# A change to a kernel

A Trainium2 kernel in Tile for eight cores. Each change is traced through the code before it is run; then its result is given, and at the end why.

## The inputs

From the reference program:

~~~python
kernel_name = 'mk_hybrid_d1_jaxref_r8_3efc69'
~~~

The reference program's inputs, by name, type and shape, before any split over the cores:

~~~text
L0_attn_a_x: bfloat16 [16, 256, 128]
L0_attn_a_Wq: bfloat16 [128, 128]
L0_attn_a_bq: bfloat16 [128]
L0_attn_a_Wk: bfloat16 [128, 128]
L0_attn_a_bk: bfloat16 [128]
L0_attn_a_Wv: bfloat16 [128, 128]
L0_attn_a_bv: bfloat16 [128]
L0_attn_a_Wo: bfloat16 [128, 128]
L0_attn_a_bo: bfloat16 [128]
L0_attn_a_nrope_freq: bfloat16 [1]
L0_attn_b_attn_w: bfloat16 [384, 128]
L0_attn_b_attn_b: bfloat16 [384]
L0_attn_b_out_w: bfloat16 [128, 128]
L0_attn_b_out_b: bfloat16 [128]
L0_ffn_w1_w: bfloat16 [512, 128]
L0_ffn_w1_s: bfloat16 [512]
L0_ffn_w2_w: bfloat16 [512, 128]
L0_ffn_w2_s: bfloat16 [512]
L0_ffn_h1_w: bfloat16 [512, 512]
L0_ffn_h1_s: bfloat16 [512]
L0_ffn_h2_w: bfloat16 [512, 512]
L0_ffn_h2_s: bfloat16 [512]
L0_ffn_w3_w: bfloat16 [128, 512]
L0_ffn_w3_s: bfloat16 [128]
~~~

## The kernel

This version passes the check below.

~~~python
import contextlib
import math
import numpy as np
import concourse.bass as bass
import concourse.tile as tile
from concourse import mybir
F32 = mybir.dt.float32
BF = mybir.dt.bfloat16
ACTF = mybir.ActivationFunctionType
ALU = mybir.AluOpType
PI = math.pi
EPS = 1e-5
BASE_FREQ = 10000.0
MIN_L = 1.0 - 17 / 100.0
SDT_L = (BASE_FREQ - MIN_L * BASE_FREQ) * 2.0
ROPE_SCALE = 2.0 * PI / 255.0
SET_EXP = "natural_log_exp_and_others"
SET_SILU = "silu_and_others"
SET_GELU = "gelu_and_others"
def input_shard_spec():
    return {"L0_attn_a_x": (("core_a", "core_b", "hbm"), None, None)}
def _consts():
    p = np.arange(128)
    d = p % 64
    spatial = d >= 32
    j = (d - 32) % 16
    c = np.zeros((128, 2), np.float32)
    c[:, 0] = np.where(spatial, -j / 16.0, 0.0)
    c[:, 1] = np.where(spatial, ROPE_SCALE, 0.0)
    return c
def kernel(tc: tile.TileContext, ins: dict, outs: list) -> None:
    nc = tc.nc
    out = outs[0][:, :, :]
    PE, ACT, DVE, POOL = nc.tensor, nc.scalar, nc.vector, nc.gpsimd
    g = lambda n: ins["L0_" + n][tuple(slice(None) for _ in ins["L0_" + n].shape)]
    with contextlib.ExitStack() as es:
        cp = es.enter_context(tc.sbuf_pool(name="cp", bufs=1))
        wk = es.enter_context(tc.sbuf_pool(name="wk", bufs=2))
        pS = es.enter_context(tc.psum_pool(name="pS", bufs=4))
        pF = es.enter_context(tc.psum_pool(name="pF", bufs=3))
        pM = es.enter_context(tc.psum_pool(name="pM", bufs=1))
        def S_t(shape, dt=F32):
            return pS.tile(shape, dt, tag="S", name="psS")
        def F_t(shape, dt=F32):
            return pF.tile(shape, dt, tag="F", name="psF")
        Mb = pM.tile([128, 2, 256], F32, tag="M", name="psM")
        mc = [0]
        def M_t(shape, dt=F32):
            mc[0] += 1
            t = Mb[:, mc[0] % 2]
            if dt != F32:
                t = t.bitcast(dt)
            n = math.prod(shape[1:])
            t = t[0 : shape[0], 0:n]
            return t if len(shape) == 2 else t.rearrange("p (a b) -> p a b", b=shape[-1])
        last_act = [None]
        def chain(bi):
            if last_act[0] is not None:
                tc.add_manual_dep(
                    bi.ins, last_act[0],
                    mybir.DependencyInfo(mybir.DependencyClass.NoSync, mybir.DependencyReason.DATA),
                    reason="activation table order",
                )
            last_act[0] = bi.ins.name
            return bi
        act = lambda *a, **k: chain(ACT.activation(*a, **k))
        table = lambda n: chain(ACT.preload_act_table_set(n))
        table(SET_SILU)
        ident = cp.tile([128, 128], BF, name="ident")
        m01 = cp.tile([128, 128], BF, name="m01")
        ones = cp.tile([128, 512], BF, name="ones")
        bpi = cp.tile([128, 2], F32, name="bpi")
        eps = cp.tile([128, 1], F32, name="eps")
        nhalf = cp.tile([128, 2], F32, name="nhalf")
        wrot = cp.tile([128, 2, 128], BF, name="wrot")
        zb = cp.tile([128, 4, 128], BF, name="zb")
        zo = cp.tile([128, 2, 128], BF, name="zo")
        zq = cp.tile([128, 5, 128], BF, name="zq")
        wqm = cp.tile([128, 4, 128], BF, name="wqm")
        tio = cp.tile([128, 2, 128], F32, name="tio")
        DVE.memset(ones[:, 0:128], 1.0)
        DVE.memset(ones[:, 128:512], 1.0)
        DVE.memset(zb[:], 0.0)
        POOL.affine_select(ident[:], ones[:, 0:128], pattern=[[1, 128]], compare_op=ALU.is_equal, fill=0.0, base=0, channel_multiplier=-1)
        DVE.memset(bpi[:, 0:1], -PI / 2)
        DVE.memset(bpi[:, 1:2], -PI / 4)
        DVE.memset(eps[:], EPS)
        DVE.memset(nhalf[:], -0.5)
        DVE.memset(wrot[:], 0.0)
        DVE.memset(zo[:], 0.0)
        POOL.iota(tio[:], pattern=[[1, 2], [2, 128]], base=0, channel_multiplier=0, allow_small_or_imprecise_dtypes=True)
        warm = F_t([128, 512])
        for _ in range(8):
            PE.matmul(warm[:], ones[:, 0:128], ones[:], start=True, stop=True)
        frq = cp.tile([128, 1], BF, name="frq")
        cst = cp.tile([128, 2], F32, name="cst")
        ctab = nc.inline_tensor(_consts(), name="ctab")
        xin = cp.tile([128, 2, 2, 128], BF, name="xin")
        wa = cp.tile([128, 4, 128], BF, name="wa")
        rows = cp.tile([1, 8, 128], BF, name="rows")
        srow = cp.tile([1, 17, 128], BF, name="srow")
        raw = {}
        for n, ot, idim in [("w1", 4, 128), ("w2", 4, 128), ("h1", 4, 512), ("h2", 4, 512), ("w3", 1, 512)]:
            raw[n] = cp.tile([128, ot, idim], BF, name="raw_" + n)
        rawb = cp.tile([128, 4, 128], BF, name="rawb")
        SC = {"w1": 0, "w2": 4, "h1": 8, "h2": 12, "w3": 16}
        def sdma(eng, n):
            nt = 1 if n == "w3" else 4
            eng.dma_start(
                out=srow[:, SC[n] : SC[n] + nt].rearrange("o t p -> o (t p)"), in_=g(f"ffn_{n}_s")[:].unsqueeze(0)
            )
        fdma = lambda n: nc.sync.dma_start(out=raw[n][:], in_=g(f"ffn_{n}_w").rearrange("(t p) i -> p t i", p=128))
        wdma = lambda i, n: nc.sync.dma_start(out=wa[:, i], in_=g("attn_a_" + n)[:, :])
        rdma = lambda dst, n: POOL.dma_start(out=dst, in_=g(n)[:].unsqueeze(0))
        xv = g("attn_a_x").rearrange("b (p j) e -> b p j e", j=2)
        nc.sync.dma_start(out=frq[:], in_=g("attn_a_nrope_freq")[:].partition_broadcast(128))
        nc.sync.dma_start(out=xin[:, 0], in_=xv[0])
        nc.sync.dma_start(out=cst[:], in_=ctab[:, :])
        nc.sync.dma_start(out=xin[:, 1], in_=xv[1])
        rdma(zb[0:1, 0], "attn_a_bq")
        rdma(zb[0:1, 1], "attn_a_bk")
        wdma(0, "Wq")
        wdma(1, "Wk")
        sdma(nc.sync, "w1")
        fdma("w1")
        sdma(nc.sync, "w2")
        wdma(2, "Wv")
        fdma("w2")
        sdma(nc.sync, "h1")
        fdma("h1")
        wdma(3, "Wo")
        sdma(nc.sync, "h2")
        fdma("h2")
        sdma(nc.sync, "w3")
        fdma("w3")
        def late_loads():
            nc.sync.dma_start(out=rows[0:1, 2], in_=g("attn_a_bv")[:].unsqueeze(0))
            nc.sync.dma_start(out=rows[0:1, 3], in_=g("attn_a_bo")[:].unsqueeze(0))
            aw = g("attn_b_attn_w").rearrange("(h c d) i -> c h d i", c=3, d=8)
            for c in range(3):
                nc.sync.dma_start(out=rawb[:, c], in_=aw[c])
            nc.sync.dma_start(out=rawb[:, 3], in_=g("attn_b_out_w")[:, :])
            ab = g("attn_b_attn_b").rearrange("(o h c d) -> o c h d", o=1, c=3, d=8)
            for c in range(3):
                nc.sync.dma_start(out=rows[:, 5 + c].rearrange("o (h d) -> o h d", d=8), in_=ab[:, c])
            nc.sync.dma_start(out=rows[:, 4], in_=g("attn_b_out_b")[:].unsqueeze(0))
        def ln_stats(X, on_act):
            st = wk.tile([128, 2, 6], F32, name="st")
            mv = wk.tile([128, 2, 2], F32, name="mv")
            rs = wk.tile([128, 2], F32, name="rs")
            for j in range(2):
                DVE.bn_stats(st[:, j], X[:, j])
            for j in range(2):
                DVE.bn_aggr(mv[:, j], st[:, j])
            if on_act:
                act(rs[:], mv[:, :, 1], ACTF.Ln, bias=eps[:])
                act(rs[:], rs[:], ACTF.Exp, scale=-0.5)
            else:
                DVE.tensor_scalar(rs[:], mv[:, :, 1], EPS, None, op0=ALU.add)
                POOL.tensor_tensor(rs[:], rs[:], nhalf[:], op=ALU.pow)
            return mv, rs
        def ln_norm(X, mv, rs, natural=False):
            xn = wk.tile([128, 2, 128], BF, name="xn")
            tp = M_t([128, 2, 128], BF)
            for j in range(2):
                DVE.tensor_scalar(xn[:, j], X[:, j], mv[:, j, 0:1], rs[:, j : j + 1], op0=ALU.subtract, op1=ALU.mult)
                PE.transpose(tp[:, j], xn[:, j], ident[:])
            xT = wk.tile([128, 2, 128], BF, name="xT")
            if natural:
                DVE.tensor_copy(xT[:].rearrange("p a b -> p (a b)").rearrange("p (t j) -> p j t", j=2), tp[:])
            else:
                DVE.tensor_copy(xT[:], tp[:])
            return xT[:].rearrange("p a b -> p (a b)")
        T = {}
        scol = cp.tile([128, 17], BF, name="scol")
        evs = [0]
        def evac(n, i, dst, src):
            if n in ("w1", "w3") or n in ("h1", "h2") and i % 2 == 0:
                ACT.copy(dst, src)
            else:
                DVE.tensor_copy(dst, src)
        def scale_cols(ns):
            ps = S_t([128, 17])
            a, z = SC[ns[0]], SC[ns[-1]] + (1 if ns[-1] == "w3" else 4)
            for i in range(a, z):
                PE.matmul(ps[:, i : i + 1], srow[0:1, i], ones[0:1, 0:1], start=True, stop=True)
            DVE.tensor_copy(scol[:, a:z], ps[:, a:z])
        dgs = {}
        def diag(n, ot):
            dg = dgs[n] = cp.tile([128, ot, 128], BF, name="dg_" + n)
            POOL.affine_select(
                dg[:], scol[:, SC[n] : SC[n] + ot].unsqueeze(2).to_broadcast([128, ot, 128]),
                pattern=[[0, ot], [1, 128]], compare_op=ALU.is_equal, fill=0.0, base=0, channel_multiplier=-1,
            )
            return dg
        def prep(n, ot, itiles, part=None):
            dst = T[n] if n in T else None
            if dst is None:
                dst = T[n] = cp.tile([128, itiles, ot * 128], BF, name="T_" + n)
            dg = dgs[n] if n in dgs else diag(n, ot)
            if ot == 4:
                for i in range(itiles) if part is None else part:
                    ps = S_t([128, ot, 128])
                    for o in range(ot):
                        PE.matmul(ps[:, o], raw[n][:, o, i * 128 : (i + 1) * 128], dg[:, o], start=True, stop=True)
                    evac(n, i, dst[:, i], ps[:].rearrange("p t o -> p (t o)"))
            else:
                ps = S_t([128, itiles, 128])
                for i in range(itiles):
                    PE.matmul(ps[:, i], raw[n][:, 0, i * 128 : (i + 1) * 128], dg[:, 0], start=True, stop=True)
                evac(n, 0, dst[:], ps[:])
        Tb = cp.tile([128, 4, 128], BF, name="T_b")
        bcol = cp.tile([128, 8], BF, name="bcol")
        def bias_a():
            ps = S_t([128, 8])
            for i in (2, 3):
                PE.matmul(ps[:, i : i + 1], rows[0:1, i], ones[0:1, 0:1], start=True, stop=True)
            DVE.tensor_copy(bcol[:, 2:4], ps[:, 2:4])
            pr = S_t([1, 128])
            PE.matmul(pr[:], bcol[:, 2:3], wa[:, 3], start=True, stop=False)
            PE.matmul(pr[:], bcol[:, 3:4], ident[:], start=False, stop=True)
            DVE.tensor_copy(zo[0:1, 0], pr[:])
        def split_heads(dst, src):
            d = dst.rearrange("p i (g k d) -> p i g k d", k=4, d=8)
            s = src.rearrange("p (g k d) -> p g k d", k=4, d=8)
            for i in range(4):
                POOL.tensor_copy(d[:, i, :, i], s[:, :, i])
        def prep_b():
            tc.keep_in_program_order(POOL.memset(wqm[:], 0.0))
            POOL.memset(zq[:], 0.0)
            split_heads(zq[0:1, 0:4], rows[0:1, 5])
            POOL.tensor_copy(zq[0:1, 4], rows[0:1, 6])
            ps = S_t([128, 4, 128], BF)
            for c in range(4):
                PE.transpose(ps[:, c], rawb[:, c], ident[:])
            DVE.tensor_copy(Tb[:], ps[:])
            split_heads(wqm[:], Tb[:, 0])
            ps = S_t([128, 2])
            for i, r in ((0, 7), (1, 4)):
                PE.matmul(ps[:, i : i + 1], rows[0:1, r], ones[0:1, 0:1], start=True, stop=True)
            DVE.tensor_copy(bcol[:, 4:6], ps[:])
            pr = S_t([1, 128])
            PE.matmul(pr[:], bcol[:, 4:5], Tb[:, 3], start=True, stop=False)
            PE.matmul(pr[:], bcol[:, 5:6], ident[:], start=False, stop=True)
            DVE.tensor_copy(zo[0:1, 1], pr[:])
        sg = cp.tile([128, 4], F32, name="sg")
        s2 = cp.tile([128, 256], F32, name="s2")
        s4 = cp.tile([128, 256], F32, name="s4")
        c2 = cp.tile([128, 256], F32, name="c2")
        c4 = cp.tile([128, 256], F32, name="c4")
        CS = cp.tile([128, 2, 256], BF, name="CS")
        tv = tio[:].rearrange("p a b -> p (a b)")
        X0 = [xin[:, b] for b in range(2)]
        def rot(eng, dst, src):
            v = dst.rearrange("p i (h s d) -> p (i h) s d", h=2, s=4)
            s = src.rearrange("p i (h s d) -> p (i h) s d", h=2, s=4)
            eng.tensor_scalar(v[:, :, 2], s[:, :, 3], -1.0, None, op0=ALU.mult)
            eng.tensor_copy(v[:, :, 3], s[:, :, 2])
        def out_proj(oT, W, z, X, natural):
            ps = M_t([128, 2, 128])
            ov = oT.rearrange("p (t j) -> p j t", j=2) if natural else oT.rearrange("p (j t) -> p j t", j=2)
            for j in range(2):
                PE.matmul(ps[:, j], ones[:, 0:128], z, start=True, stop=False)
                PE.matmul(ps[:, j], ov[:, j], W, start=False, stop=True)
            X1 = wk.tile([128, 2, 128], F32, name="X1", bufs=6)
            DVE.tensor_tensor(X1[:], ps[:], X[:], op=ALU.add)
            return X1
        class AttnA:
            def __init__(self, b, X, xT):
                self.b, self.X, self.xT = b, X, xT
                self.pool = S_t if b else F_t
                self.ev, self.r = [], []
            def qk(self):
                for i in range(2):
                    ps = self.pool([128, 2, 256])
                    for r, w in ((0, wa), (1, wrot)):
                        PE.matmul(ps[:, r], zb[:, 2 * r + i], ones[:, 0:256], start=True, stop=False)
                        PE.matmul(ps[:, r], w[:, i], self.xT, start=False, stop=True)
                    ev = wk.tile([128, 2, 256], BF, name=f"ev{i}")
                    chain(ACT.copy(ev[:], ps[:]))
                    self.ev.append(ev)
            def v(self):
                pv = self.pool([128, 2, 2, 64])
                for kt in range(2):
                    PE.matmul(
                        pv[:, kt].rearrange("p h d -> p (h d)"), self.xT[:, kt * 128 : (kt + 1) * 128], wa[:, 2],
                        start=True, stop=True,
                    )
                self.V = wk.tile([128, 2, 2, 65], BF, name="Va")
                POOL.memset(self.V[:, :, :, 64:65], 1.0)
                chain(ACT.copy(self.V[:, :, :, 0:64], pv[:]))
            def rope(self):
                for i in range(2):
                    ev = self.ev[i]
                    DVE.tensor_tensor(ev[:], ev[:], CS[:], op=ALU.mult)
                    r = wk.tile([128, 256], BF, name=f"qk{i}")
                    DVE.tensor_tensor(r[:], ev[:, 0], ev[:, 1], op=ALU.add)
                    self.r.append(r)
            def scores(self, h):
                q, k = self.r
                if h == 0:
                    self.P = wk.tile([128, 2, 2, 256], BF, name="Pa")
                sp = self.pool([128, 2, 256])
                sl = slice(64 * h, 64 * h + 64)
                for kt in range(2):
                    PE.matmul(sp[:, kt], k[sl, kt * 128 : (kt + 1) * 128], q[sl, :], start=True, stop=True)
                act(self.P[:, h], sp[:], ACTF.Exp, scale=0.125)
            def av(self):
                po = self.pool([128, 2, 2, 65])
                for t in range(2):
                    for h in range(2):
                        for kt in range(2):
                            PE.matmul(
                                po[:, t, h], self.P[:, h, kt, t * 128 : (t + 1) * 128], self.V[:, kt, h],
                                start=kt == 0, stop=kt == 1,
                            )
                rc = wk.tile([128, 2, 2, 1], F32, name="rca")
                DVE.reciprocal(rc[:], po[:, :, :, 64:65])
                self.o = wk.tile([128, 4, 64], BF, name="oa")
                DVE.tensor_tensor(
                    self.o[:], po[:, :, :, 0:64].rearrange("p t h d -> p (t h) d"),
                    rc[:].rearrange("p t h o -> p (t h) o").to_broadcast([128, 4, 64]), op=ALU.mult,
                )
            def tr(self):
                tp = M_t([128, 2, 128], BF)
                for t in range(2):
                    PE.transpose(tp[:, t], self.o[:, 2 * t : 2 * t + 2].rearrange("p h d -> p (h d)"), ident[:])
                self.oT = wk.tile([128, 256], BF, name="oTa")
                DVE.tensor_copy(self.oT[:], tp[:].rearrange("p t q -> p (t q)"))
            def proj(self):
                return out_proj(self.oT[:], wa[:, 3], zo[:, 0], self.X, False)
        class Ffn:
            def __init__(self, b, X, pool, last=None, tanh=False):
                self.b, self.X, self.pool, self.last, self.tanh = b, X, pool, last, tanh
                self.p1, self.p2, self.ph = [None] * 2, [None] * 2, {}
            def stats(self, on_act):
                self.st = ln_stats(self.X, on_act)
            def norm(self):
                self.xT = ln_norm(self.X, *self.st)
            def up(self, hf):
                if hf == 0:
                    self.h = wk.tile([128, 4, 256], BF, name="h0")
                for n, ll in (("w1", self.p1), ("w2", self.p2)):
                    ps = ll[hf] = self.pool([128, 2, 256])
                    for oo in range(2):
                        o = 2 * hf + oo
                        PE.matmul(ps[:, oo], T[n][:, 0, o * 128 : (o + 1) * 128], self.xT, start=True, stop=True)
            def silu(self, hf):
                hs = self.h[:, 2 * hf : 2 * hf + 2]
                p1, p2 = self.p1[hf], self.p2[hf]
                if self.tanh:
                    th = wk.tile([128, 2, 256], F32, name="th")
                    s = wk.tile([128, 2, 256], F32, name="s1")
                    act(th[:], p1[:], ACTF.Tanh, scale=0.5)
                    DVE.scalar_tensor_tensor(s[:], th[:], 1.0, p1[:], op0=ALU.add, op1=ALU.mult)
                    DVE.scalar_tensor_tensor(hs, s[:], 0.5, p2[:], op0=ALU.mult, op1=ALU.mult)
                else:
                    s = wk.tile([128, 2, 256], BF, name="s0")
                    act(s[:], p1[:], ACTF.Silu)
                    DVE.tensor_tensor(hs, s[:], p2[:], op=ALU.mult)
            def mm(self, n, o):
                if o % 2 == 0:
                    self.ph[o // 2] = self.pool([128, 2, 256])
                ps = self.ph[o // 2]
                for kt in range(4):
                    PE.matmul(ps[:, o % 2], T[n][:, kt, o * 128 : (o + 1) * 128], self.h[:, kt], start=kt == 0, stop=kt == 3)
            def gelu(self, n, hf):
                if hf == 0:
                    self.hn = wk.tile([128, 4, 256], BF, name="h_" + n)
                act(self.hn[:, 2 * hf : 2 * hf + 2], self.ph[hf][:], ACTF.Gelu)
                if hf == 1:
                    self.h = self.hn
            def w3(self):
                ps = M_t([128, 2, 128])
                for j in range(2):
                    for kt in range(4):
                        PE.matmul(ps[:, j], self.h[:, kt, j * 128 : (j + 1) * 128], T["w3"][:, kt], start=kt == 0, stop=kt == 3)
                if self.last is not None:
                    DVE.tensor_tensor(self.last, ps[:], self.X[:], op=ALU.add)
                else:
                    X1 = wk.tile([128, 2, 128], F32, name="X1", bufs=6)
                    DVE.tensor_tensor(X1[:], ps[:], self.X[:], op=ALU.add)
                    return X1
        mb = m01[:].unsqueeze(1).to_broadcast([128, 4, 128])
        class AttnB:
            def __init__(self, b, X):
                self.b, self.X = b, X
                self.cp = DVE.tensor_copy if b else ACT.copy
            def stats(self, on_act):
                self.st = ln_stats(self.X, on_act)
            def norm(self):
                self.xT = ln_norm(self.X, *self.st, True)
            def q(self, half):
                if half == 0:
                    self.qm = wk.tile([128, 4, 256], BF, name="qm")
                    self.P0 = wk.tile([128, 4, 4, 256], BF, name="P0")
                    self.P1 = wk.tile([128, 4, 4, 128], BF, name="P1")
                pq = S_t([128, 2, 256])
                for ii in range(2):
                    i = 2 * half + ii
                    PE.matmul(pq[:, ii], zq[:, i], ones[:, 0:256], start=True, stop=False)
                    PE.matmul(pq[:, ii], wqm[:, i], self.xT, start=False, stop=True)
                self.cp(self.qm[:, 2 * half : 2 * half + 2], pq[:])
            def k(self):
                self.kk = wk.tile([128, 256], BF, name="kb")
                pk = F_t([128, 256])
                PE.matmul(pk[:], zq[:, 4], ones[:, 0:256], start=True, stop=False)
                PE.matmul(pk[:], Tb[:, 1], self.xT, start=False, stop=True)
                DVE.tensor_copy(self.kk[:], pk[:])
            def v(self):
                pv = F_t([128, 2, 128])
                for kt in range(2):
                    PE.matmul(pv[:, kt], self.xT[:, kt * 128 : (kt + 1) * 128], Tb[:, 2], start=True, stop=True)
                self.V = wk.tile([128, 2, 16, 9], BF, name="Vb")
                tc.keep_in_program_order(POOL.memset(self.V[:, :, :, 8:9], 1.0))
                DVE.tensor_copy(self.V[:, :, :, 0:8], pv[:].rearrange("p t (h d) -> p t h d", d=8))
            def s(self, n):
                jp, n = divmod(n, 6)
                j = 2 * jp + n % 2
                i2 = n // 2
                sl = slice(32 * j, 32 * j + 32)
                k, qm = self.kk, self.qm
                if i2 < 2:
                    ps = S_t([128, 2, 256])
                    PE.matmul(ps[:], k[sl, 0:128], qm[sl, 2 * i2 : 2 * i2 + 2, :], start=True, stop=True)
                    act(self.P0[:, j, 2 * i2 : 2 * i2 + 2], ps[:], ACTF.Exp, scale=1.0 / math.sqrt(8.0))
                    pv0 = self.P0[:, j, 2 * i2 : 2 * i2 + 2, 0:128]
                    POOL.affine_select(pv0, pv0, pattern=[[0, 2], [1, 128]], compare_op=ALU.is_ge, fill=0.0, base=0, channel_multiplier=-1)
                else:
                    ps = S_t([128, 4, 128])
                    PE.matmul(ps[:], k[sl, 128:256], qm[sl, :, 128:256], start=True, stop=True)
                    act(self.P1[:, j], ps[:], ACTF.Exp, scale=1.0 / math.sqrt(8.0))
                    DVE.tensor_tensor(self.P1[:, j], self.P1[:, j], mb, op=ALU.mult)
            def av(self, j):
                if j == 0:
                    self.po = F_t([128, 2, 16, 9])
                po, P0, P1, V = self.po, self.P0, self.P1, self.V
                for i in range(4):
                    h = 4 * j + i
                    for t in range(2):
                        PE.matmul(po[:, t, h], P0[:, j, i, t * 128 : (t + 1) * 128], V[:, 0, h], start=True, stop=t == 0)
                        if t == 1:
                            PE.matmul(po[:, t, h], P1[:, j, i], V[:, 1, h], start=False, stop=True)
            def div(self):
                rc = wk.tile([128, 2, 16, 1], F32, name="rcb")
                DVE.reciprocal(rc[:], self.po[:, :, :, 8:9])
                self.o = wk.tile([128, 2, 16, 8], BF, name="ob")
                DVE.tensor_tensor(
                    self.o[:].rearrange("p t h d -> p (t h) d"),
                    self.po[:, :, :, 0:8].rearrange("p t h d -> p (t h) d"),
                    rc[:].rearrange("p t h o -> p (t h) o").to_broadcast([128, 32, 8]),
                    op=ALU.mult,
                )
            def tr(self):
                tp = M_t([128, 2, 128], BF)
                for t in range(2):
                    PE.transpose(tp[:, t], self.o[:, t].rearrange("p h d -> p (h d)"), ident[:])
                self.oT = wk.tile([128, 256], BF, name="oTb")
                DVE.tensor_copy(self.oT[:], tp[:].rearrange("p t q -> p (t q)"))
            def proj(self):
                return out_proj(self.oT[:], Tb[:, 3], zo[:, 1], self.X, True)
        y = cp.tile([128, 2, 256], BF, name="y")
        every = cp.tile([128, 2, 8, 256], BF, name="every")
        act(sg[:, 0:1], frq[:], ACTF.Tanh, scale=0.5)
        with tc.manual_schedule(engines={mybir.EngineType.DVE, mybir.EngineType.Pool, mybir.EngineType.PE, mybir.EngineType.Activation}):
            DVE.tensor_scalar(sg[:, 0:1], sg[:, 0:1], 0.5 * SDT_L, 0.5 * SDT_L + MIN_L * BASE_FREQ, op0=ALU.mult, op1=ALU.add)
            POOL.tensor_tensor(sg[:, 1:2], sg[:, 0:1], cst[:, 0:1], op=ALU.pow)
            lns = [ln_stats(X0[0], False)]
            DVE.tensor_scalar(sg[:, 2:3], sg[:, 1:2], cst[:, 1:2], 0.5, op0=ALU.mult, op1=ALU.mult)
            DVE.tensor_scalar(sg[:, 3:4], sg[:, 1:2], cst[:, 1:2], 0.25, op0=ALU.mult, op1=ALU.mult)
            act(s2[:], tv, ACTF.Sin, bias=bpi[:, 0:1], scale=sg[:, 2:3])
            act(s4[:], tv, ACTF.Sin, bias=bpi[:, 1:2], scale=sg[:, 3:4])
            act(c2[:], s2[:], ACTF.Square)
            act(c4[:], s4[:], ACTF.Square)
            lns.append(ln_stats(X0[1], False))
            rot(DVE, zb[0:1, 2:4], zb[0:1, 0:2])
            rot(DVE, wrot[:], wa[:, 0:2])
            A = [AttnA(0, X0[0], ln_norm(X0[0], *lns[0]))]
            A.append(AttnA(1, X0[1], ln_norm(X0[1], *lns[1])))
            A[0].qk()
            scale_cols(("w1", "w2"))
            diag("w1", 4)
            diag("w2", 4)
            DVE.tensor_scalar(CS[:, 0], c2[:], 2.0, -1.0, op0=ALU.mult, op1=ALU.add)
            DVE.tensor_scalar(c4[:], c4[:], 4.0, -2.0, op0=ALU.mult, op1=ALU.add)
            DVE.tensor_tensor(CS[:, 1], c4[:], s2[:], op=ALU.mult)
            A[1].qk()
            table(SET_EXP)
            A[0].rope()
            A[0].v()
            prep("w1", 4, 1)
            A[1].rope()
            A[1].v()
            A[0].scores(0)
            A[0].scores(1)
            prep("w2", 4, 1)
            scale_cols(("h1", "h2", "w3"))
            diag("h1", 4)
            diag("h2", 4)
            diag("w3", 1)
            late_loads()
            A[1].scores(0)
            A[1].scores(1)
            prep("h1", 4, 4, (0, 1))
            A[0].av()
            prep("h1", 4, 4, (2, 3))
            A[0].tr()
            A[1].av()
            bias_a()
            prep("h2", 4, 4, (0,))
            F0 = Ffn(0, A[0].proj(), F_t)
            A[1].tr()
            prep("h2", 4, 4, (1,))
            F0.stats(True)
            F1 = Ffn(1, A[1].proj(), S_t)
            table(SET_SILU)
            prep("h2", 4, 4, (2, 3))
            prep("w3", 1, 4)
            POOL.affine_select(m01[:], ones[:, 0:128], pattern=[[1, 128]], compare_op=ALU.is_ge, fill=0.0, base=0, channel_multiplier=-1)
        F0.norm()
        F1.stats(False)
        F0.up(0)
        F0.silu(0)
        F1.norm()
        F0.up(1)
        F0.silu(1)
        F1.up(0)
        F1.silu(0)
        F1.up(1)
        F1.silu(1)
        table(SET_GELU)
        for f in (F0, F1):
            for hf in range(2):
                f.mm("h1", 2 * hf)
                f.mm("h1", 2 * hf + 1)
                f.gelu("h1", hf)
        prep_b()
        with tc.manual_schedule(engines={mybir.EngineType.PE}):
            for f in (F0, F1):
                for hf in range(2):
                    f.mm("h2", 2 * hf)
                    f.mm("h2", 2 * hf + 1)
                    f.gelu("h2", hf)
                    if f is F1 and hf == 0:
                        B0 = AttnB(0, F0.w3())
                        B0.stats(False)
            table(SET_EXP)
            B1 = AttnB(1, F1.w3())
            B0.norm()
            B1.stats(False)
            B0.q(0)
            B0.k()
            B0.s(0)
            B0.s(1)
            B0.q(1)
            B0.s(2)
            B0.s(3)
            B0.v()
            B1.norm()
            B0.s(4)
            B0.s(5)
            B1.q(0)
            B1.k()
            B0.s(6)
            B0.s(7)
            B1.q(1)
            B0.av(0)
            B0.s(8)
            B0.s(9)
            B1.v()
            B0.av(1)
            B0.s(10)
            B0.s(11)
            B1.s(0)
            B1.s(1)
            B0.av(2)
            B1.s(2)
            B1.s(3)
            B0.av(3)
            B0.div()
            B1.s(4)
            B1.s(5)
            B0.tr()
            B1.s(6)
            B1.s(7)
            G0 = Ffn(0, B0.proj(), F_t, y[:, 0].rearrange("p (j e) -> p j e", j=2))
            G0.stats(False)
            B1.av(0)
            B1.s(8)
            B1.s(9)
            B1.av(1)
            B1.s(10)
            B1.s(11)
            table(SET_SILU)
            G0.norm()
            B1.av(2)
            G0.up(0)
            B1.av(3)
            B1.div()
            G0.up(1)
            B1.tr()
            G0.silu(0)
            G0.silu(1)
            table(SET_GELU)
            G1 = Ffn(1, B1.proj(), S_t, y[:, 1].rearrange("p (j e) -> p j e", j=2), True)
            G1.stats(False)
            G0.mm("h1", 0)
            G0.mm("h1", 1)
            G0.gelu("h1", 0)
            G0.mm("h1", 2)
            G1.norm()
            G0.mm("h1", 3)
            G0.gelu("h1", 1)
            G1.up(0)
            G1.silu(0)
            G1.up(1)
            G1.silu(1)
            for o in range(4):
                G0.mm("h2", o)
                if o % 2:
                    G0.gelu("h2", o // 2)
            for o in range(4):
                G1.mm("h1", o)
                if o % 2:
                    G1.gelu("h1", o // 2)
            G0.w3()
            for o in range(4):
                G1.mm("h2", o)
                if o % 2:
                    G1.gelu("h2", o // 2)
            G1.w3()
        ov = out.rearrange("(r b) (p j) e -> p b r (j e)", b=2, j=2)
        with tc.collective(replica_groups=[list(range(8))], shared_outs=[every[:]], sems=2) as cc:
            for b in range(2):
                inc = cc.remote_dma_broadcast_einops(every[:, b], y[:, b], remote_sem=cc.sems[b], repeat="R p f -> S p R f")
                cc.wait_inc(cc.sems[b], inc, acquire=[every[:, b]])
        for b in range(2):
            nc.sync.dma_start(out=ov[:, b], in_=every[:, b])
~~~

## The check

Each version is built for the chip and then run in the instruction-level simulator with its race detector on. The run must end, and the outputs must be finite and agree with the reference within bounds. A version can fail by a data race, a semaphore race, a deadlock, NaN or inf, wrong values, a read of memory that it has not written, or a refusal by the build. The simulator fills memory that was never written with NaN and refuses most reads of bytes that still belong to an earlier tile. Tile gives a tile its slot at its first write; tiles of one tag take their slots in the order in which the code first writes them, while other ready work may be reordered; a deadlock over slots is found when the kernel is built.

## Change 1, to the kernel above

~~~diff
--- before.py
+++ after.py
@@ -18,7 +18,12 @@
 SET_SILU = "silu_and_others"
 SET_GELU = "gelu_and_others"
 def input_shard_spec():
-    return {"L0_attn_a_x": (("core_a", "core_b", "hbm"), None, None)}
+    c = ("core_a", "core_b", "hbm")
+    spec = {"L0_attn_a_x": (c, None, None), "L0_attn_b_attn_w": (c, None), "L0_attn_b_out_w": (c, None)}
+    for n in ("w1", "w2", "h1", "h2", "w3"):
+        spec[f"L0_ffn_{n}_w"] = (c, None)
+        spec[f"L0_ffn_{n}_s"] = (c,)
+    return spec
 def _consts():
     p = np.arange(128)
     d = p % 64
@@ -98,20 +103,14 @@
         xin = cp.tile([128, 2, 2, 128], BF, name="xin")
         wa = cp.tile([128, 4, 128], BF, name="wa")
         rows = cp.tile([1, 8, 128], BF, name="rows")
-        srow = cp.tile([1, 17, 128], BF, name="srow")
-        raw = {}
-        for n, ot, idim in [("w1", 4, 128), ("w2", 4, 128), ("h1", 4, 512), ("h2", 4, 512), ("w3", 1, 512)]:
-            raw[n] = cp.tile([128, ot, idim], BF, name="raw_" + n)
-        rawb = cp.tile([128, 4, 128], BF, name="rawb")
-        SC = {"w1": 0, "w2": 4, "h1": 8, "h2": 12, "w3": 16}
-        def sdma(eng, n):
-            nt = 1 if n == "w3" else 4
-            eng.dma_start(
-                out=srow[:, SC[n] : SC[n] + nt].rearrange("o t p -> o (t p)"), in_=g(f"ffn_{n}_s")[:].unsqueeze(0)
-            )
-        fdma = lambda n: nc.sync.dma_start(out=raw[n][:], in_=g(f"ffn_{n}_w").rearrange("(t p) i -> p t i", p=128))
+        rh = cp.tile([128, 512], BF, name="rh")
+        rw = cp.tile([128, 128], BF, name="rw")
+        r3 = cp.tile([16, 512], BF, name="r3")
+        rb = cp.tile([64, 128], BF, name="rb")
+        sc16 = cp.tile([128, 3], BF, name="sc16")
         wdma = lambda i, n: nc.sync.dma_start(out=wa[:, i], in_=g("attn_a_" + n)[:, :])
-        rdma = lambda dst, n: POOL.dma_start(out=dst, in_=g(n)[:].unsqueeze(0))
+        rdma = lambda dst, n, eng=POOL: eng.dma_start(out=dst, in_=g(n)[:].unsqueeze(0))
+        sdma = lambda p, c, n, m, eng: eng.dma_start(out=sc16[p : p + m, c : c + 1], in_=g(f"ffn_{n}_s")[:].unsqueeze(1))
         xv = g("attn_a_x").rearrange("b (p j) e -> b p j e", j=2)
         nc.sync.dma_start(out=frq[:], in_=g("attn_a_nrope_freq")[:].partition_broadcast(128))
         nc.sync.dma_start(out=xin[:, 0], in_=xv[0])
@@ -119,31 +118,29 @@
         nc.sync.dma_start(out=xin[:, 1], in_=xv[1])
         rdma(zb[0:1, 0], "attn_a_bq")
         rdma(zb[0:1, 1], "attn_a_bk")
+        nc.sync.dma_start(out=rw[0:64], in_=g("ffn_w1_w")[:, :])
+        nc.sync.dma_start(out=rw[64:128], in_=g("ffn_w2_w")[:, :])
         wdma(0, "Wq")
         wdma(1, "Wk")
-        sdma(nc.sync, "w1")
-        fdma("w1")
-        sdma(nc.sync, "w2")
+        sdma(0, 1, "w1", 64, nc.sync)
+        sdma(64, 1, "w2", 64, nc.sync)
+        nc.sync.dma_start(out=rh[0:64], in_=g("ffn_h1_w")[:, :])
+        nc.sync.dma_start(out=rh[64:128], in_=g("ffn_h2_w")[:, :])
+        sdma(0, 0, "h1", 64, nc.sync)
+        sdma(64, 0, "h2", 64, nc.sync)
         wdma(2, "Wv")
-        fdma("w2")
-        sdma(nc.sync, "h1")
-        fdma("h1")
+        nc.sync.dma_start(out=r3[:], in_=g("ffn_w3_w")[:, :])
+        sdma(0, 2, "w3", 16, nc.sync)
+        nc.sync.dma_start(out=rb[0:48], in_=g("attn_b_attn_w")[:, :])
+        nc.sync.dma_start(out=rb[48:64], in_=g("attn_b_out_w")[:, :])
         wdma(3, "Wo")
-        sdma(nc.sync, "h2")
-        fdma("h2")
-        sdma(nc.sync, "w3")
-        fdma("w3")
         def late_loads():
-            nc.sync.dma_start(out=rows[0:1, 2], in_=g("attn_a_bv")[:].unsqueeze(0))
-            nc.sync.dma_start(out=rows[0:1, 3], in_=g("attn_a_bo")[:].unsqueeze(0))
-            aw = g("attn_b_attn_w").rearrange("(h c d) i -> c h d i", c=3, d=8)
-            for c in range(3):
-                nc.sync.dma_start(out=rawb[:, c], in_=aw[c])
-            nc.sync.dma_start(out=rawb[:, 3], in_=g("attn_b_out_w")[:, :])
+            rdma(rows[0:1, 2], "attn_a_bv", nc.sync)
+            rdma(rows[0:1, 3], "attn_a_bo", nc.sync)
             ab = g("attn_b_attn_b").rearrange("(o h c d) -> o c h d", o=1, c=3, d=8)
             for c in range(3):
                 nc.sync.dma_start(out=rows[:, 5 + c].rearrange("o (h d) -> o h d", d=8), in_=ab[:, c])
-            nc.sync.dma_start(out=rows[:, 4], in_=g("attn_b_out_b")[:].unsqueeze(0))
+            rdma(rows[0:1, 4], "attn_b_out_b", nc.sync)
         def ln_stats(X, on_act):
             st = wk.tile([128, 2, 6], F32, name="st")
             mv = wk.tile([128, 2, 2], F32, name="mv")
@@ -171,45 +168,42 @@
             else:
                 DVE.tensor_copy(xT[:], tp[:])
             return xT[:].rearrange("p a b -> p (a b)")
-        T = {}
-        scol = cp.tile([128, 17], BF, name="scol")
-        evs = [0]
-        def evac(n, i, dst, src):
-            if n in ("w1", "w3") or n in ("h1", "h2") and i % 2 == 0:
-                ACT.copy(dst, src)
-            else:
-                DVE.tensor_copy(dst, src)
-        def scale_cols(ns):
-            ps = S_t([128, 17])
-            a, z = SC[ns[0]], SC[ns[-1]] + (1 if ns[-1] == "w3" else 4)
-            for i in range(a, z):
-                PE.matmul(ps[:, i : i + 1], srow[0:1, i], ones[0:1, 0:1], start=True, stop=True)
-            DVE.tensor_copy(scol[:, a:z], ps[:, a:z])
-        dgs = {}
-        def diag(n, ot):
-            dg = dgs[n] = cp.tile([128, ot, 128], BF, name="dg_" + n)
-            POOL.affine_select(
-                dg[:], scol[:, SC[n] : SC[n] + ot].unsqueeze(2).to_broadcast([128, ot, 128]),
-                pattern=[[0, ot], [1, 128]], compare_op=ALU.is_equal, fill=0.0, base=0, channel_multiplier=-1,
-            )
-            return dg
-        def prep(n, ot, itiles, part=None):
-            dst = T[n] if n in T else None
-            if dst is None:
-                dst = T[n] = cp.tile([128, itiles, ot * 128], BF, name="T_" + n)
-            dg = dgs[n] if n in dgs else diag(n, ot)
-            if ot == 4:
-                for i in range(itiles) if part is None else part:
-                    ps = S_t([128, ot, 128])
-                    for o in range(ot):
-                        PE.matmul(ps[:, o], raw[n][:, o, i * 128 : (i + 1) * 128], dg[:, o], start=True, stop=True)
-                    evac(n, i, dst[:, i], ps[:].rearrange("p t o -> p (t o)"))
-            else:
-                ps = S_t([128, itiles, 128])
-                for i in range(itiles):
-                    PE.matmul(ps[:, i], raw[n][:, 0, i * 128 : (i + 1) * 128], dg[:, 0], start=True, stop=True)
-                evac(n, 0, dst[:], ps[:])
-        Tb = cp.tile([128, 4, 128], BF, name="T_b")
+        mineA = cp.tile([128, 384], BF, name="mineA")
+        mineB = cp.tile([128, 384], BF, name="mineB")
+        gA = cp.tile([128, 8, 384], BF, name="gA")
+        gB = cp.tile([128, 8, 384], BF, name="gB")
+        scf = cp.tile([128, 3], F32, name="scf")
+        def w_scale():
+            DVE.tensor_copy(scf[:, 1:2], sc16[:, 1:2])
+            DVE.tensor_scalar(rw[:], rw[:], scf[:, 1:2], None, op0=ALU.mult)
+            DVE.tensor_copy(scf[:, 0:1], sc16[:, 0:1])
+            DVE.tensor_scalar(rh[:], rh[:], scf[:, 0:1], None, op0=ALU.mult)
+            DVE.tensor_copy(scf[0:16, 2:3], sc16[0:16, 2:3])
+            DVE.tensor_scalar(r3[:], r3[:], scf[0:16, 2:3], None, op0=ALU.mult)
+        def w_part():
+            ps = S_t([128, 1024], BF)
+            PE.transpose(ps[:, 0:128], rw[:], ident[:])
+            for kt in range(4):
+                PE.transpose(ps[:, 128 + 128 * kt : 256 + 128 * kt], rh[:, kt * 128 : (kt + 1) * 128], ident[:])
+            for kt in range(4):
+                PE.transpose(ps[:, 640 + 16 * kt : 656 + 16 * kt], r3[:, kt * 128 : (kt + 1) * 128], ident[0:16, 0:16])
+            PE.transpose(ps[:, 704:768], rb[:], ident[0:64, 0:64])
+            hv = ps[:, 128:640].rearrange("p (k n o) -> p n k o", k=4, n=2)
+            ACT.copy(mineA[:, 0:128], ps[:, 0:128])
+            ACT.copy(mineA[:, 128:384].rearrange("p (k o) -> p k o", k=4), hv[:, 0])
+            ACT.copy(mineB[:, 0:256].rearrange("p (k o) -> p k o", k=4), hv[:, 1])
+            ACT.copy(mineB[:, 256:384], ps[:, 640:768])
+        def w_gather():
+            with tc.collective(replica_groups=[list(range(8))], shared_outs=[gA[:], gB[:]], sems=2) as cc:
+                for i, (m, e) in enumerate(((mineA, gA), (mineB, gB))):
+                    inc = cc.remote_dma_broadcast_einops(e[:], m[:], remote_sem=cc.sems[i], repeat="R p f -> S p R f")
+                    cc.wait_inc(cc.sems[i], inc, acquire=[e[:]])
+        def W(n, kt, o):
+            t, c = {"w1": (gA, 0), "w2": (gA, 64), "h1": (gA, 128 + 64 * kt), "h2": (gB, 64 * kt)}[n]
+            return t[:, 2 * o : 2 * o + 2, c : c + 64]
+        w3T = lambda kt: gB[:, :, 256 + 16 * kt : 272 + 16 * kt]
+        obT = lambda: gB[:, :, 368:384]
+        Tb = cp.tile([128, 3, 128], BF, name="T_b")
         bcol = cp.tile([128, 8], BF, name="bcol")
         def bias_a():
             ps = S_t([128, 8])
@@ -230,17 +224,18 @@
             POOL.memset(zq[:], 0.0)
             split_heads(zq[0:1, 0:4], rows[0:1, 5])
             POOL.tensor_copy(zq[0:1, 4], rows[0:1, 6])
-            ps = S_t([128, 4, 128], BF)
-            for c in range(4):
-                PE.transpose(ps[:, c], rawb[:, c], ident[:])
-            DVE.tensor_copy(Tb[:], ps[:])
+            for c in range(3):
+                ACT.copy(
+                    Tb[:, c].rearrange("p (r h d) -> p r h d", r=8, d=8),
+                    gB[:, :, 320:368].rearrange("p r (h c d) -> p c r h d", h=2, c=3)[:, c],
+                )
             split_heads(wqm[:], Tb[:, 0])
             ps = S_t([128, 2])
             for i, r in ((0, 7), (1, 4)):
                 PE.matmul(ps[:, i : i + 1], rows[0:1, r], ones[0:1, 0:1], start=True, stop=True)
             DVE.tensor_copy(bcol[:, 4:6], ps[:])
             pr = S_t([1, 128])
-            PE.matmul(pr[:], bcol[:, 4:5], Tb[:, 3], start=True, stop=False)
+            PE.matmul(pr[:], bcol[:, 4:5], obT(), start=True, stop=False)
             PE.matmul(pr[:], bcol[:, 5:6], ident[:], start=False, stop=True)
             DVE.tensor_copy(zo[0:1, 1], pr[:])
         sg = cp.tile([128, 4], F32, name="sg")
@@ -344,7 +339,7 @@
                     ps = ll[hf] = self.pool([128, 2, 256])
                     for oo in range(2):
                         o = 2 * hf + oo
-                        PE.matmul(ps[:, oo], T[n][:, 0, o * 128 : (o + 1) * 128], self.xT, start=True, stop=True)
+                        PE.matmul(ps[:, oo], W(n, 0, o), self.xT, start=True, stop=True)
             def silu(self, hf):
                 hs = self.h[:, 2 * hf : 2 * hf + 2]
                 p1, p2 = self.p1[hf], self.p2[hf]
@@ -363,7 +358,7 @@
                     self.ph[o // 2] = self.pool([128, 2, 256])
                 ps = self.ph[o // 2]
                 for kt in range(4):
-                    PE.matmul(ps[:, o % 2], T[n][:, kt, o * 128 : (o + 1) * 128], self.h[:, kt], start=kt == 0, stop=kt == 3)
+                    PE.matmul(ps[:, o % 2], W(n, kt, o), self.h[:, kt], start=kt == 0, stop=kt == 3)
             def gelu(self, n, hf):
                 if hf == 0:
                     self.hn = wk.tile([128, 4, 256], BF, name="h_" + n)
@@ -374,7 +369,7 @@
                 ps = M_t([128, 2, 128])
                 for j in range(2):
                     for kt in range(4):
-                        PE.matmul(ps[:, j], self.h[:, kt, j * 128 : (j + 1) * 128], T["w3"][:, kt], start=kt == 0, stop=kt == 3)
+                        PE.matmul(ps[:, j], self.h[:, kt, j * 128 : (j + 1) * 128], w3T(kt), start=kt == 0, stop=kt == 3)
                 if self.last is not None:
                     DVE.tensor_tensor(self.last, ps[:], self.X[:], op=ALU.add)
                 else:
@@ -458,7 +453,7 @@
                 self.oT = wk.tile([128, 256], BF, name="oTb")
                 DVE.tensor_copy(self.oT[:], tp[:].rearrange("p t q -> p (t q)"))
             def proj(self):
-                return out_proj(self.oT[:], Tb[:, 3], zo[:, 1], self.X, True)
+                return out_proj(self.oT[:], obT(), zo[:, 1], self.X, True)
         y = cp.tile([128, 2, 256], BF, name="y")
         every = cp.tile([128, 2, 8, 256], BF, name="every")
         act(sg[:, 0:1], frq[:], ACTF.Tanh, scale=0.5)
@@ -475,12 +470,11 @@
             lns.append(ln_stats(X0[1], False))
             rot(DVE, zb[0:1, 2:4], zb[0:1, 0:2])
             rot(DVE, wrot[:], wa[:, 0:2])
+            w_scale()
             A = [AttnA(0, X0[0], ln_norm(X0[0], *lns[0]))]
             A.append(AttnA(1, X0[1], ln_norm(X0[1], *lns[1])))
             A[0].qk()
-            scale_cols(("w1", "w2"))
-            diag("w1", 4)
-            diag("w2", 4)
+            w_part()
             DVE.tensor_scalar(CS[:, 0], c2[:], 2.0, -1.0, op0=ALU.mult, op1=ALU.add)
             DVE.tensor_scalar(c4[:], c4[:], 4.0, -2.0, op0=ALU.mult, op1=ALU.add)
             DVE.tensor_tensor(CS[:, 1], c4[:], s2[:], op=ALU.mult)
@@ -488,35 +482,24 @@
             table(SET_EXP)
             A[0].rope()
             A[0].v()
-            prep("w1", 4, 1)
             A[1].rope()
             A[1].v()
-            A[0].scores(0)
-            A[0].scores(1)
-            prep("w2", 4, 1)
-            scale_cols(("h1", "h2", "w3"))
-            diag("h1", 4)
-            diag("h2", 4)
-            diag("w3", 1)
             late_loads()
-            A[1].scores(0)
-            A[1].scores(1)
-            prep("h1", 4, 4, (0, 1))
+            for h in range(2):
+                A[0].scores(h)
+            for h in range(2):
+                A[1].scores(h)
+            bias_a()
             A[0].av()
-            prep("h1", 4, 4, (2, 3))
             A[0].tr()
             A[1].av()
-            bias_a()
-            prep("h2", 4, 4, (0,))
             F0 = Ffn(0, A[0].proj(), F_t)
             A[1].tr()
-            prep("h2", 4, 4, (1,))
             F0.stats(True)
             F1 = Ffn(1, A[1].proj(), S_t)
             table(SET_SILU)
-            prep("h2", 4, 4, (2, 3))
-            prep("w3", 1, 4)
             POOL.affine_select(m01[:], ones[:, 0:128], pattern=[[1, 128]], compare_op=ALU.is_ge, fill=0.0, base=0, channel_multiplier=-1)
+        w_gather()
         F0.norm()
         F1.stats(False)
         F0.up(0)
~~~

### Trace

1. Hunks in order.
 - The shard spec now also splits `attn_w`, `out_w`, the five ffn weights and their scales eight ways.
 - `srow`, `raw`, `rawb` go. `rh`, `rw`, `r3`, `rb`, `sc16` come, with DMAs on the sync queue.
 - `late_loads` drops the `rawb` loads.
 - `scale_cols`, `diag`, `prep`, `evac` go. `w_scale` (DVE), `w_part` (PE and ACT, one tile of tag S) and `w_gather` (collective, two semaphores, `gA`, `gB`) come, with views `W`, `w3T`, `obT`.
 - `Tb` shrinks to three blocks, filled by ACT from `gB`.
 - The matmuls of `up`, `mm`, `w3` and `proj` read the views.
 - The schedule loses the preps, `bias_a` moves before `A[0].av()`, and `w_gather()` follows the manual block.

2. Shard shapes. The old loads fix the full sizes: w1, w2 [512,128]; h1, h2 [512,512]; w3 [128,512]; attn_w [384,128]; out_w [128,128]. An eighth is 64, 64, 64, 64, 16, 48 and 16 rows. `rw[0:64]`, `rw[64:128]`, `rh` halves of 64x512, `r3` [16,512], `rb[0:48]` and `rb[48:64]` all match. Every byte of the four tiles is loaded.

3. Is an unwritten part of `sc16` read? Column 1 gets rows 0..63 from w1 and 64..127 from w2; column 0 gets h1 and h2; column 2 gets rows 0..15 only. `w_scale` reads columns 0 and 1 in full and `sc16[0:16, 2:3]`, then `scf[0:16, 2:3]`. All reads are covered. The pointer scalar is fp32 [P,1] on the partitions of its tensor. Row p of `rw` is an output feature, so the factor is the one that the diagonal matmul applied, and the result is again rounded once to bf16.

4. In-place `tensor_scalar` on `rw`, `rh`, `r3`: output and input coincide exactly, so each address is read before it is written. The Trainium skill's VectorE page warns that a pointer scalar just written by the same engine is read stale without a semaphore. Here `scf` is a tile, and Tile records the read after the write and emits the wait. That closes.

5. `w_part` bank. `S_t([128, 1024], BF)` is 2048 bytes, exactly one bank. Writes: 0:128; kt=0 128:256, kt=3 512:640; w3 kt=0 640:656, kt=3 688:704; rb 704:768. They are disjoint, even in length and start on 4-byte boundaries (640*2=1280, 688*2=1376). Is any accumulation disturbed when transposes clear bits? The tile has its own bank and nothing in it accumulates. `r3` slice [16,128] with `ident[0:16,0:16]` gives [128,16]; `rb` [64,128] with `ident[0:64,0:64]` gives [128,64]. Shapes fit, and output dtype equals input dtype.

6. Evacuation. `hv` views 128:640 as (k=4, n=2, o=64): for kt=2, h1 sits at 384:448 and h2 at 448:512, matching the halves of `rh`. `mineA` receives 0:128 and 128:384; `mineB` receives 0:256 and 256:384 from `ps[:, 640:768]`, which is w3 (64) plus rb (64). Both 384-column tiles are full. ACT reads PSUM and writes SBUF, which is legal. A copy is filler in every table set, per the Trainium skill's ScalarE page, so its place before SET_EXP is harmless.

7. Indices of the views. `W("w1",0,o)` takes ranks 2o and 2o+1, columns 0:64: for o=0 rows 0..127, o=1 rows 128..255, o=3 ranks 6,7 rows 384..511. w2 is at 64. h1 at 128+64kt ends at 384 for kt=3; h2 at 64kt ends at 256. `w3T(3)` is 304:320; `obT` is 368:384, column 16r+o. attn_w occupies 320:368, 48 columns for heads 2r and 2r+1 in order (h c d); the rearrange selects c and leaves (r,h,d), strides 384, 24, 1, and head order 2r+h equals the old `(h d)` order. The bias rows still come from the unsplit `attn_b`.

8. Rank order: does R equal the shard index? x uses the same tuple, and the final output orders `every` by R into `(r b)`, which must match x's shards. The weights use the same tuple and the same replica group, so the order agrees.

9. Matmul operand forms. Stationary [128,2,64] has 128 columns against 128 output partitions. Moving [128,8,16] has 128 elements against outputs `ps[:, j]` [128,128] and `pr[:]` [1,128]. Might the build insist on equal dimension lists? The lines show only equal forms before, and the Trainium skill does not forbid extra free dimensions; dim 0 is the partition and later dims are element steps. Element counts agree. A residual risk of refusal remains, not supported by a printed line.

10. Collective. The gather has the form of the output one: source [128,384], destination [128,8,384], one semaphore per broadcast, `wait_inc` acquiring `e[:]` before readers. Could a fast core write a peer's `gA` early? It has no earlier occupant, being a bufs=1 tile of its own name, and `shared_outs` declares both. Could the two collectives confuse increments? Each context asks for its own `cc.sems`, with two increments sources on separate entries, and all first-gather traffic is waited before later compute on that core. `mineA` and `mineB` are never rewritten.

11. Deadlock. Every core sends without needing a peer's weights: `mineA` depends only on local loads. Manual order on DVE: `w_scale` precedes `ln_norm`, waits only on sync DMAs, and those wait on no compute. S slots: w_part 1, A[1].qk 2, v 1, scores 2, bias_a 2 of four rotating; every predecessor's evacuation stands earlier in program order (qk copies, V copy, exp). `bias_a` needs rows 2, 3 from `late_loads`, emitted earlier, and `wa[:, 3]`. `A[1].av` takes an S slot after them. No cycle.

12. `prep_b`: ACT reads `gB` after acquire, writes `Tb[:, 0..2]`; readers use indices 0, 1, 2 only, and index 3 was replaced by `obT()` in both places. No name removed (`T`, `scol`, `rawb`, `srow`) is still used. `gA` and `gB` take 12288 bytes per partition while `raw_`, `T_` and `dg_` tiles of greater total go, so space shrinks.

13. Weighing. No unwritten read, wrong index or wait cycle was found. The riskiest new access is the PE read of `gA` in `F0.up(0)`, ordered by `cc.wait_inc(cc.sems[i], inc, acquire=[e[:]])`. The forecast is a pass, with the three-dimensional matmul operands and the second collective as the remaining doubt.

Verdict before the run: it passes the check (chance of passing: 77 in 100).

### Result

The version was refused by the build.

~~~text
AssertionError: matmul: the stationary operand (lhsT) lowers to [[3072, 128], [384, 2], [1, 64]], which must be a [K, M] pattern with exactly one free dimension (got 3 dims including the partition dim); slice or rearrange lhsT so its free dims merge (the compiler back end: "RHS AP can only have one free dimension")
~~~

## Trying a fix

The message says that a matmul's stationary operand keeps two free dimensions: 128 partitions at step 3072, then [384, 2] and [1, 64]. 3072 is 8 * 384, the row of `gA` or `gB`; 384 is one rank's block, 2 the ranks `2 * o : 2 * o + 2`, 64 one rank's outputs. `return t[:, 2 * o : 2 * o + 2, c : c + 64]` makes that view, and 64 at step 1 followed by a jump to 384 cannot merge. The change put it in `up` and `mm`; `F0.up(0)` is the first user, so likely the one refused. One repair is to give 128 outputs at one step. Regrouping after the gather cures all four weights and leaves the sends alone. `w3T` and `obT()` are moving operands, outside the rule quoted.

~~~diff
--- before.py
+++ after.py
@@ -199,7 +199,13 @@
                     inc = cc.remote_dma_broadcast_einops(e[:], m[:], remote_sem=cc.sems[i], repeat="R p f -> S p R f")
                     cc.wait_inc(cc.sems[i], inc, acquire=[e[:]])
+            for e, a, z in ((gA, 0, 6), (gB, 6, 10)):
+                DVE.tensor_copy(
+                    wc[:, a:z].rearrange("p k (r o) -> p r k o", r=8),
+                    e[:, :, 0 : 64 * (z - a)].rearrange("p r (k o) -> p r k o", o=64),
+                )
+        wc = cp.tile([128, 10, 512], BF, name="wc")
         def W(n, kt, o):
-            t, c = {"w1": (gA, 0), "w2": (gA, 64), "h1": (gA, 128 + 64 * kt), "h2": (gB, 64 * kt)}[n]
-            return t[:, 2 * o : 2 * o + 2, c : c + 64]
+            k = {"w1": 0, "w2": 1, "h1": 2 + kt, "h2": 6 + kt}[n]
+            return wc[:, k, 128 * o : 128 * o + 128]
         w3T = lambda kt: gB[:, :, 256 + 16 * kt : 272 + 16 * kt]
         obT = lambda: gB[:, :, 368:384]
~~~

Each `W` view is now 128 adjacent elements, one free dimension, and rank r's 64 outputs land at 64r, so feature order is kept. The copies read acquired tiles, and no core's sends depend on its own copies, so no wait cycle arises. `wc` adds 10240 bytes per partition, less than the removed `raw_` and `T_` tiles took. The doubt left is a fault hidden behind the refusal, such as the moving [128, 8, 16] operands against flat outputs, or the gather itself. Chance of passing: 76 in 100.

The patched version passed the check.

The pass confirms that contiguous 128-column `wc` slices cure the refusal, and that moving operands `w3T` and `obT()` are accepted with two free dimensions; the patched version was not run on a chip. "no core's sends depend on its own copies" holds only for the weight gather: the final broadcast of `y` depends on `wc`. The matmuls no longer read w1, w2, h1 and h2 straight from `gA` and `gB`, and the two DVE copies wait for the gather; w3 is still read from `gB`.

## Why change 1 failed

The rule comes from the message: a stationary operand must be a [K, M] pattern whose free dimensions merge into exactly one. Before the change, `T[n][:, kt, o * 128 : (o + 1) * 128]` kept it, because each `T` tile laid all of a weight's output features side by side. The gather split them by rank.

On a chip. The build refuses this version, so no program exists and nothing reaches a chip.

The trace in hindsight. Step 9 went wrong. It had the right operand in hand, "Stationary [128,2,64] has 128 columns against 128 output partitions", but asked only whether the dimension lists must be equal. It took a supposed lack of a prohibition as support, and matched element counts instead of lowering the slice.

The stationary operands of the passing kernel, such as `raw[n][:, o, i * 128 : (i + 1) * 128]`, `ov[:, j]` and `P1[:, j, i]`, all have one free dimension. The two-dimensional `qm[sl, :, 128:256]` appears only as the moving operand. That contrast marked the new form as untried. Step 7 computed the ranks and columns correctly and wrote strides for the attn_w view, but not for `W`.

Step 10 also erred in "all first-gather traffic is waited before later compute on that core". `cc.wait_inc` holds no engine here; this core's later accesses to the acquired `gA` or `gB` wait for the count.

To carry over. When a change gives a matmul's stationary operand a new view, of a gathered buffer or any other, write out its lowered steps and check that the free dimensions merge into one. A moving operand that passes with two free dimensions does not show that the stationary one may have them.
